# Routed mixture-of-experts layers around segmented local and global attention

A Trainium2 kernel in raw Bass, and a series of changes to it. Each change is traced through the code, then its result is given.

The kernel keeps 4096 tokens as 32 tiles of 128 rows in `xres` and gives each engine its own instruction program, ordered by hand-placed semaphores. The routing pass walks 16 pairs of tiles: the vector engine normalises into `xn`, the tensor engine transposes and forms gate logits in PSUM bank `RT`, the scalar engine copies to `xnt` and takes the exponential, and the vector engine selects six experts and computes slots. Pool scatters the finished `rows` into `dispatch_rows`, while a shared expert runs beside the routing in banks 0 to 3. Later passes run the experts over 224 blocks, sum the answers, and perform attention with a second routing pass interleaved into it. Counters such as `s.xn`, `s.xts`, `s.sel` and `s.scat` state how many tiles, pairs or transfers must be finished before a buffer or bank is used again.

## The inputs

The reference program's inputs, by name, type and shape:

~~~text
L0_attn_x: float32 [1, 4096, 256]
L0_attn_w_in_local: float32 [768, 256]
L0_attn_b_in_local: float32 [768]
L0_attn_w_out_local: float32 [256, 256]
L0_attn_b_out_local: float32 [256]
L0_attn_w_in_global: float32 [768, 256]
L0_attn_b_in_global: float32 [768]
L0_attn_w_out_global: float32 [256, 256]
L0_attn_b_out_global: float32 [256]
L0_ffn_gate_weight: float32 [32, 256]
L0_ffn_e_score_correction_bias: float32 [32]
L0_ffn_experts_gate_up: float32 [32, 256, 256]
L0_ffn_experts_down: float32 [32, 256, 128]
L0_ffn_shared_gate_w: float32 [256, 256]
L0_ffn_shared_up_w: float32 [256, 256]
L0_ffn_shared_down_w: float32 [256, 256]
~~~

## The kernel

This version passes the check below. Parts that the changes do not touch are left out, as marked.

~~~python
from contextlib import ExitStack
import numpy as np
import concourse.bass as bass
from concourse import mybir
F32 = mybir.dt.float32
I32 = mybir.dt.int32
U32 = mybir.dt.uint32
ALU = mybir.AluOpType
ACT = mybir.ActivationFunctionType
X_AXIS = mybir.AxisListType.X
P = 128
D = 256
KC = D // P
T = 4096
NT = T // P
E = 32
I = 128
SI = 256
TOPK = 6
NG = 8
GS = E // NG
TOPG = 4
SCALE = 2.5
HALF = 0.5
SEG = 64
NSEG = T // SEG
HL, HDL = 8, 32
HG, HDG = 4, 64
EPS = 1e-5
ROW = D + 2 * E
COL_W, COL_DEST = D, D + E
CAP = P + T
NOWHERE = 2 * T * TOPK
NB = 224
MAGIC = 0x5F3759DF
FILLER, CHOSEN = -3.0e38, 3.0e38
def positive(eng, sem, value):
    if isinstance(value, int) and value <= 0:
        return
    eng.wait_ge(sem, value)
# ... lines 41 to 46 left out
def visits(i, r, n, per):
    return per * (i // n) if isinstance(i, int) else i * (per // n) - (per // n) * r
def exists(i):
    return not isinstance(i, int) or 0 <= i < NT
def pair_exists(p):
    return not isinstance(p, int) or 0 <= p < NT // 2
def pairs_by_two(eng, body, last):
    body(0, 0)
    body(1, 1)
    with eng.Fori(1, NT // 4 - 1) as g:
        body(g * 2, 0)
        body(g * 2 + 1, 1)
    for p in range(NT // 2 - 2, last):
        body(p, p % 2)
# ... lines 61 to 65 left out
    def did(self, ins):
        ins.then_inc(self.sem, 1)
        self.n += 1
    def sync(self):
        self.eng.wait_ge(self.sem, self.base + self.n)
# ... lines 71 to 73 left out
def build(nc, x_in, gate_t, gate_bias, wgu_in, wdn_in, wsg_in, wsu_in, wsd_in,
          wi_l, bi_l, wo_l, bo_l, wi_g, bi_g, wo_g, bo_g, out):
    ctx = ExitStack()
    with ctx:
        def sb(name, shape, dt=F32):
            return ctx.enter_context(nc.sbuf_tensor(name, shape, dt))
        def sem(name):
            return ctx.enter_context(nc.semaphore(name))
        rows_dram = nc.dram_tensor("dispatch_rows", [E * CAP, ROW], F32).ap()
        answers_dram = nc.dram_tensor("answers", [T * TOPK, D], F32).ap()
        xnt_dram = nc.dram_tensor("normed_transposed", [NT, P, D], F32).ap()
# ... lines 85 to 152 left out
        PARTS = ((0, 4), (4, TOPK))
# ... lines 154 to 205 left out
        ps = ctx.enter_context(nc.psum_tensor("ps", [P, 8, 512], F32))
# ... lines 207 to 281 left out
        R = [RouteSems(n) for n in range(2)]
        X = [ExpertSems(n) for n in range(2)]
# ... lines 284 to 312 left out
        N_SMALL = 16 * 8
        N_SHARED = 16 * 3
        X_PIECES = (0, 4, 8, NT)
        def load_inputs(sp):
            x_tiles = x_in.rearrange("b (n p) d -> p (b n) d", p=P)
            for k in range(3):
                sp.dma_start(xres[:, X_PIECES[k]:X_PIECES[k + 1], :],
                             x_tiles[:, X_PIECES[k]:X_PIECES[k + 1], :]).then_inc(ld_x[k], 16)
                if k == 0:
                    sp.dma_start(wgate[:], gate_t.rearrange("(c p) e -> p c e", p=P)).then_inc(ld_gate, 16)
# ... lines 323 to 349 left out
        def sp_route(sp, s, more=None):
            def store(i, j):
                sp.wait_ge(s.xts, i + 1)
                sp.dma_start(xnt_dram[bass.ds(i, 1)].rearrange("a p d -> (a p) d"),
                             xnt[:, j, :]).then_inc(s.store[j], 16)
            def pair(p):
                if more:
                    more(p)
                else:
                    for j in range(2):
                        store(p * 2 + j, j)
# ... lines 361 to 369 left out
            def body(g, peeled):
                for q in range(4):
                    n = g * 4 + q
                    first = sp.value_load(itab[0:1, bass.ds(n + 2 * P, 1)], min_val=0, max_val=E * CAP - P)
                    if not peeled:
                        sp.wait_ge(s.tx, n - 3)
                        sp.wait_ge(s.pick, n * 2 - 6)
                    sp.dma_start(blk[:, q, :], rows_dram[bass.ds(first, P), :]).then_inc(s.ld[q], 16)
# ... lines 378 to 440 left out
            iota(iota_cap[:], [[CAP, E]], P, 0)
            iota(iota_thr[:], [[P, E]], 0, 0)
            iota(iota_blk[:], [[P, 2]], 0, 1)
            iota(tok6[:], [[TOPK * P, NT]], -1, TOPK)
            iota(magic[:], [[0, 1]], MAGIC, 0)
        N_CONST = 9
        def pool_route_fours(pool, s):
            def pair(p, q0):
                pool.wait_ge(s.slots, p + 1)
                pool.wait_ge(s.rx, p + 1)
                pool.sem_inc(s.take, 1)
                for m in range(2 * TOPK):
                    if m == 4 and pair_exists(p + 2):
                        pool.wait_ge(s.xn, p * 2 + 6)
                        pool.sem_inc(s.take, 1)
                    if m == 8 and pair_exists(p + 1):
                        pool.wait_ge(s.sel, p + 2)
                        pool.sem_inc(s.take, 1)
                    q, k = q0 + m // TOPK, m % TOPK
                    pool.indirect_dma_start(
                        out=rows_dram, out_offset=bass.IndirectOffsetOnAxis(ap=idx[:, q, k:k + 1], axis=0),
                        in_=rows[:, q, :], in_offset=None).then_inc(s.scat[q], 16)
            with pool.Fori(0, NT // 4 - 1) as g:
                pair(g * 2, 0)
                pair(g * 2 + 1, 2)
            for p in range(NT // 2 - 2, NT // 2):
                pair(p, 2 * (p % 2))
        def pool_route_paced(pool, s):
            def step_of(i, k):
                return ((a_s, i + 1), (a_o, i), (a_qk, i + 3), (a_out, i), (a_v, i + 2), (a_pt, i + 1))[k]
            def pair(p, q0):
                pool.wait_ge(s.slots, p + 1)
                pool.wait_ge(s.rx, p + 1)
                pool.sem_inc(s.take, 1)
                for t in range(2):
                    i = p * 2 + (6 + t)
                    for k in range(TOPK):
                        if exists(i):
                            event, value = step_of(i, k)
                            if not isinstance(value, int) or value <= NT:
                                pool.wait_ge(event, value)
                                pool.sem_inc(s.take, 1)
                        q = q0 + t
                        pool.indirect_dma_start(
                            out=rows_dram, out_offset=bass.IndirectOffsetOnAxis(ap=idx[:, q, k:k + 1], axis=0),
                            in_=rows[:, q, :], in_offset=None).then_inc(s.scat[q], 16)
# ... lines 487 to 500 left out
        def pool_sum(pool, s):
            for i in range(NT):
                two = sums_of[i % 3][1]
                pool.wait_ge(s.ans[1][i % 3], 16 * (i // 3 + 1))
                pool.tensor_tensor(two[:, 0:D], two[:, 0:D], two[:, D:], ALU.add).then_inc(s.pair, 1)
        def pool_combine(pool, s):
            def body(i, j):
                for k, sums in enumerate((two_sums[j][:, 0, :], two_sums[j][:, 1, :], third_sum[j])):
                    pool.wait_ge(s.red, i * 2 + (1 if k < 2 else 2))
                    if k:
                        pool.wait_ge(s.part, i * 3 + k)
                    pool.sem_inc(ppassed, 1)
                    pool.tensor_tensor(xtile(i), xtile(i), sums, ALU.add).then_inc(s.part, 1)
            by_pairs(pool, NT, body)
        QK, HD, VO, RT = 4, 5, 6, 7
        T2, OUT = 0, HD
        V0 = D
        RK_ATTEND = 1
        AFTER_S = P
        LG0, RK0 = 2 * P, 2 * P + 2 * E
        def mm(out_, lhs, rhs, start=True, stop=True):
            return nc.tensor.matmul(out_, lhs, rhs, start=start, stop=stop)
        def pe_route_t(pe, s, i, q):
            pe.wait_ge(s.xn, i + 1)
            positive(pe, s.xts, i)
            for c in range(KC):
                m = pe.transpose(ps[:, RT, c * P:(c + 1) * P], xn[:, q, c * P:(c + 1) * P], ident[:])
            m.then_inc(s.xt, 1)
        def pe_route_lg(pe, s, i, q):
            pe.wait_ge(s.xts, i + 1)
            j = q % 2
            for c in range(KC):
                m = mm(ps[:, RT, LG0 + j * E:LG0 + (j + 1) * E], xnt[:, j, c * P:(c + 1) * P], wgate[:, c, :],
                       start=(c == 0), stop=(c == KC - 1))
            if j == 1:
                m.then_inc(s.lg, 1)
        def pe_route_rk(pe, s, p, bank):
            pe.wait_ge(s.sel, p + 1)
            rk = lambda k, n: ps[:, bank, RK0 + k * E:RK0 + (k + n) * E]
            mm(rk(0, 3), before[:], sel[:], stop=False)
            mm(rk(1, 2), ones[:], sel[:, 0:1, :].to_broadcast([P, 2, E]), start=False, stop=False)
            mm(rk(2, 1), ones[:], sel[:, 1, :], start=False).then_inc(s.rk, 1)
        SHARED_GU, SHARED_DN = 0, 2
        def pe_shared_gu(pe, s, i, j):
            positive(pe, s.sh_h, i - 1)
            for k in range(4):
                for c in range(KC):
                    m = mm(ps[:, SHARED_GU + j, k * P:(k + 1) * P], wsgu[:, c, k * P:(k + 1) * P],
                           xnt[:, j, c * P:(c + 1) * P], start=(c == 0), stop=(c == KC - 1))
            m.then_inc(s.sh_gu, 1)
        def pe_shared_dn(pe, s, i, j):
            pe.wait_ge(s.sh_h, i + 1)
            positive(pe, s.sh_x, i - 1)
            for c in range(SI // P):
                m = mm(ps[:, SHARED_DN + j, 0:D], hsh[:, j, c * P:(c + 1) * P], wsd[:, c, :],
                       start=(c == 0), stop=(c == SI // P - 1))
            m.then_inc(s.sh_d, 1)
        def pe_route(pe, s):
            def transposed(p, k):
                if pair_exists(p):
                    for t in range(2):
                        if t == 0:
                            positive(pe, s.ex, p)
                        pe_route_t(pe, s, p * 2 + t, 2 * k + t)
                        pe_route_lg(pe, s, p * 2 + t, 2 * k + t)
            def gate_up(p):
                if pair_exists(p):
                    for t in range(2):
                        pe_shared_gu(pe, s, p * 2 + t, t)
            def body(p, k):
                transposed(p + 1, 1 - k)
                positive(pe, s.rkr, p)
                pe_route_rk(pe, s, p, VO)
                for t in range(2):
                    pe_shared_dn(pe, s, p * 2 + t, t)
                gate_up(p + 1)
            transposed(0, 0)
            pe.wait_ge(ld_shared, N_SHARED)
            gate_up(0)
            pairs_by_two(pe, body, NT // 2)
        def pe_table(pe, s):
            pe.wait_ge(s.cnt, 1)
            for k in range(4):
                m = mm(ps[:, 0, k * P:(k + 1) * P], ones[:], diag[:, k, :])
            for h in range(2):
                m = mm(ps[:, 1, h * P:(h + 1) * P], ones[:], diag_twice[:, h, :])
            m.then_inc(s.bc, 1)
        TX, GU, HT, DN = 0, 2, 4, 6
        def pe_experts(pe, s):
            now = [pe.alloc_register(f"expert_now{j}_{s.n}") for j in range(2)]
            old = [pe.alloc_register(f"expert_old{j}_{s.n}") for j in range(2)]
# ... lines 592 to 597 left out
            def tx(n, q):
                pe.wait_ge(s.ld[q], 16 * (n // 4 + 1) if isinstance(n, int) else n * 4 + (16 - 4 * q))
                for c in range(KC):
                    m = pe.transpose(ps[:, TX + q % 2, c * P:(c + 1) * P], blk[:, q, c * P:(c + 1) * P], ident[:])
                m.then_inc(s.tx, 1)
            def step(n, q, m=None):
# ... lines 604 to 621 left out
                if m is None or 1 <= n < NB + 1:
                    pe.wait_ge(s.h, n)
                    pe.transpose(ps[:, HT + 1 - j, 0:P], hb[:, 1 - j, :], ident[:]).then_inc(s.ht, 1)
                if m is None or n + 2 < NB:
                    tx(n + 2, (q + 2) % 4)
# ... lines 627 to 638 left out
        def pe_combine(pe, s):
            def gate_up(i, q):
                pe.wait_ge(s.xs[q], 16 * (i // 4 + 1) if isinstance(i, int) else i * 4 + (16 - 4 * q))
                for k in range(4):
                    for c in range(KC):
                        m = mm(ps[:, q % 2, k * P:(k + 1) * P], wsgu[:, c, k * P:(k + 1) * P],
                               xs[:, q, c * P:(c + 1) * P], start=(c == 0), stop=(c == KC - 1))
                m.then_inc(s.gu, 1)
# ... lines 647 to 663 left out
        def pe_sum(pe, s):
            def body(i, q):
                j = i % 3
                four = sums_of[j][0]
                pe.wait_ge(s.ans[0][j], 16 * (i // 3 + 1))
                positive(pe, s.sum, i - 3)
                for k in range(4):
                    m = mm(ps[:, q, 0:D], ident[:], four[:, k * D:(k + 1) * D], start=(k == 0), stop=(k == 3))
                m.then_inc(s.four, 1)
# ... lines 673 to 694 left out
            pe_t2(pe, 2)
            def last_means():
                pe.wait_ge(m_w, NT // 4)
                pe.wait_ge(a_xts, 4)
                mm(ps[:, EARLY, 0:NSEG], ones[:], minus_mean[:].rearrange("p n g -> p (n g)")).then_inc(g_p, 1)
                for i in range(NT - 4, NT):
                    m = mean(i)
# ... lines 702 to 704 left out
        GAT = 2 * P
        FIRST_K = VO
# ... lines 707 to 712 left out
        def pe_seg_qkv(pe):
            xg = lambda c: seg_t[:, c * NSEG:(c + 1) * NSEG]
            pe.wait_ge(g_v, 1)
            for m_ in range(4):
                for c in range(KC):
# ... lines 718 to 742 left out
        def pe_seg_turn(pe):
            pe.wait_ge(g_v, 6)
            for c in range(KC):
                m = pe.transpose(ps[:, GL, c * NSEG:(c + 1) * NSEG], red[0:NSEG, c * P:(c + 1) * P],
                                 ident[0:NSEG, 0:NSEG])
            m.then_inc(g_p, 1)
        def pe_seg_out(pe):
            pe.wait_ge(g_v, 7)
            for c in range(KC):
                m = mm(ps[0:NSEG, GL, D:2 * D], seg_ot[:, c * NSEG:(c + 1) * NSEG], wog[:, c, :],
                       start=(c == 0), stop=(c == KC - 1))
            m.then_inc(g_p, 1)
        def pe_late(pe):
            pe.wait_ge(g_v, 8)
            pe.wait_ge(late_s, 2)
            for t in range(2):
                m = mm(ps[:, GL, t * D:(t + 1) * D], late[t][:], glob[:])
            m.then_inc(late_p, 1)
        def pe_qk(pe, n, half, done, k, bank=QK):
            pe.wait_ge(a_xts, n)
            positive(pe, a_pts, done)
# ... lines 764 to 770 left out
        def pe_v(pe, i, n):
# ... lines 772 to 779 left out
            m.then_inc(a_v, 1)
        def pe_t2(pe, i, bank=T2, at_=AFTER_S):
            pe.wait_ge(a_xn, i + 1)
            positive(pe, a_ex, i - 3)
            positive(pe, a_xts, i)
            for c in range(KC):
                m = pe.transpose(ps[:, bank, at_ + c * P:at_ + (c + 1) * P], xn2[:, c * P:(c + 1) * P], ident[:])
            m.then_inc(a_xt, 1)
        def pe_out(pe, i):
# ... lines 789 to 797 left out
            else:
                if isinstance(i, int) and i == 2:
                    pe.wait_ge(g_v, 8)
                mm(ps[:, OUT, D:2 * D], selt[:], glob[:], start=False, stop=True).then_inc(a_out, 1)
        def pe_mix(pe, i, j):
# ... lines 803 to 812 left out
        def pe_attend(pe, i, j, k, between):
# ... lines 814 to 820 left out
            else:
                pe.wait_ge(a_xts, min(i + 4, NT) if isinstance(i, int) else i + 4)
            if isinstance(i, int) and i == 2:
                pe.wait_ge(g_v, 4)
            for c in range(2):
                for g in range(2):
# ... lines 827 to 858 left out
        def pe_pass_b(pe, s, last_means):
            def body(p, k):
                def first():
                    if pair_exists(p - 2):
                        pe.wait_ge(s.ex, p - 1)
                    pe_route_t(pe, s, p * 2 - 2, 2 * (1 - k))
                def ranks():
                    if pair_exists(p - 2):
                        pe.wait_ge(a_ex, min(p * 2 + 2, NT) if isinstance(p, int) else p * 2 + 2)
                        pe_route_rk(pe, s, p - 2, RK_ATTEND)
                def second():
                    pe_route_lg(pe, s, p * 2 - 2, 2 * (1 - k))
                    pe_route_t(pe, s, p * 2 - 1, 2 * (1 - k) + 1)
                def before_prob():
                    ranks()
                    if pair_exists(p - 1):
                        second()
                odd = {}
                odd["before prob"] = before_prob
                if pair_exists(p - 1):
                    odd["after v"] = first
                    odd["last"] = lambda: pe_route_lg(pe, s, p * 2 - 1, 2 * (1 - k) + 1)
                if pair_exists(p - 3):
                    pe.wait_ge(s.rkr, p - 2)
                if pair_exists(p):
                    even = {}
                    if isinstance(p, int) and p < 2:
                        even, more = beside[2 * p], beside[2 * p + 1]
                        odd = {place: (lambda a=odd.get(place), b=more.get(place): [f() for f in (a, b) if f])
                               for place in ("after scores", "after qk", "after v", "before prob", "last")}
                    pe_attend(pe, p * 2, 0, k, even)
                    pe_attend(pe, p * 2 + 1, 1, k, odd)
                else:
                    if p == NT // 2:
                        pe_mix(pe, NT - 1, 1)
                        pe_out(pe, NT - 1)
                    ranks()
                    if pair_exists(p - 1):
                        first()
                        second()
                        odd["last"]()
            beside = [{"after scores": lambda: pe_t2(pe, 3, EARLY, 0), "after qk": last_means,
                       "before prob": lambda: pe.wait_ge(g_v, 1)},
                      {"after scores": lambda: pe_seg_qkv(pe), "before prob": lambda: pe_seg_scores(pe)},
                      {"after scores": lambda: pe_seg_prob(pe), "after qk": lambda: pe_seg_mix(pe),
                       "after v": lambda: pe_seg_turn(pe), "before prob": lambda: pe_seg_out(pe),
                       "last": lambda: pe_late(pe)}, {}]
            pairs_by_two(pe, body, NT // 2 + 2)
        def act_route_xt(act, s, i, q):
            j = q % 2
            act.wait_ge(s.xt, i + 1)
            if s is R[0]:
                positive(act, s.sh_gu, i - 1)
            else:
                positive(act, s.store[j], visits(i, j, 2, 16))
            act.copy(xnt[:, j, :], ps[:, RT, 0:D]).then_inc(s.xts, 1)
        def act_route_ex(act, s, p):
            act.wait_ge(s.lg, p + 1)
            positive(act, s.sel, p)
            act.activation(ex[:], ps[:, RT, LG0:LG0 + 2 * E].rearrange("p (t e) -> p t e", t=2),
                           ACT.Exp, scale=-1.0).then_inc(s.ex, 1)
        def act_route_rows(act, s, p, k):
            for q in (2 * k, 2 * k + 1):
                positive(act, s.scat[q], visits(p, k, 2, 16 * TOPK))
            act.wait_ge(s.xn, p * 2 + 2)
            act.copy(rows[:, 2 * k:2 * k + 2, 0:D], xn[:, 2 * k:2 * k + 2, :]).then_inc(s.rx, 1)
        def act_route(act, s):
            def transposed(p, k):
                if pair_exists(p):
                    for t in range(2):
                        act_route_xt(act, s, p * 2 + t, 2 * k + t)
                    act_route_ex(act, s, p)
            def shared(p):
                for t in range(2):
                    act.wait_ge(s.sh_gu, p * 2 + t + 1)
                    positive(act, s.sh_h, p * 2 + t - 1)
                    act.activation(ssg[:, t, :], ps[:, SHARED_GU + t, 0:SI], ACT.Silu).then_inc(s.sh_sg, 1)
            def body(p, k):
                shared(p)
                transposed(p + 1, 1 - k)
                act_route_rows(act, s, p, k)
            transposed(0, 0)
            pairs_by_two(act, body, NT // 2)
        def act_experts(act, s):
            def xt_copy(n, j):
                act.wait_ge(s.tx, n + 1)
                positive(act, s.gu, n - 1)
                act.copy(xbt[:, j, :], ps[:, TX + j, 0:D]).then_inc(s.xt, 1)
            def step(n, j, m=None):
                if m is None or n < NB:
                    act.wait_ge(s.gu, n + 1)
                    positive(act, s.h, n - 1)
                    act.activation(sg[:, j, :], ps[:, GU + j, 0:I], ACT.Silu).then_inc(s.sg, 1)
                if m is None or n >= 1:
                    act.wait_ge(s.ht, n)
                    positive(act, s.d, n - 2)
                    act.copy(hbt[:, 1 - j, :], ps[:, HT + 1 - j, 0:P]).then_inc(s.hts, 1)
                if m is None or n + 2 < NB:
                    xt_copy(n + 2, j)
# ... lines 958 to 969 left out
            def body(i, j):
                act.wait_ge(s.gu, i + 1)
                positive(act, s.h, i - 1)
                act.activation(ssg[:, j, :], ps[:, j, 0:SI], ACT.Silu).then_inc(s.sg, 1)
# ... lines 974 to 982 left out
        def act_seg_exp(act):
            act.wait_ge(g_v, 4)
            act.activation(seg_sub[0:NSEG, 0:HG, :], seg_sub[0:NSEG, HG:2 * HG, :], ACT.Exp,
                           scale=float(HDG) ** -0.5).then_inc(g_a, 1)
        def act_v(act, i, j):
            act.wait_ge(a_v, i + 1)
            positive(act, a_o, i - 1)
            act.copy(vv[:, j, :], ps[:, VO, V0:V0 + D]).then_inc(a_vs, 1)
        def act_qk(act, p, half, k, bank=QK):
            act.wait_ge(a_qk, p * 2 + 1 + half)
            positive(act, a_s, p * 2 - 2 + 2 * half)
# ... lines 994 to 999 left out
        def act_heads(act, i):
            act.wait_ge(a_o, i + 1)
            positive(act, a_out, i)
            act.copy(ot.rearrange("p (c q) -> p c q", c=KC), ps[:, HD:VO + 1, 0:P]).then_inc(a_ots, 1)
            act.copy(selt[:].rearrange("s (g t) -> s g t", g=2),
                     ident[0:NSEG, bass.ds(i * 2, 2)].unsqueeze(2).to_broadcast([NSEG, 2, SEG])
                     ).then_inc(a_sel, 1)
        def act_xt(act, i, n, bank=T2, at_=AFTER_S):
            act.wait_ge(a_xt, i + 1)
            positive(act, a_v, i - 3)
            act.copy(rows_t(n), ps[:, bank, at_:at_ + D]).then_inc(a_xts, 1)
        def act_prob(act, i):
            act.wait_ge(a_pt, i + 1)
            positive(act, a_o, i)
            act.copy(pt.rearrange("p (g r) q -> p g (r q)", g=2), ps[:, QK:QK + 2, 0:4 * SEG]).then_inc(a_pts, 1)
        def act_attend(act, i, p, j, k, between):
            def turn(place):
# ... lines 1017 to 1040 left out
        def act_pass_b(act, s):
            def body(p, k):
                even, odd = {}, {}
                if isinstance(p, int) and p == 1:
                    even["first"] = lambda: act_seg_exp(act)
                if pair_exists(p - 2):
                    even["first"] = lambda: act_route_ex(act, s, p - 2)
                if pair_exists(p - 1):
                    odd["after v"] = lambda: act_route_xt(act, s, p * 2 - 2, 2 * (1 - k))
                def last():
                    if pair_exists(p - 1):
                        act_route_xt(act, s, p * 2 - 1, 2 * (1 - k) + 1)
                    if pair_exists(p - 2):
                        act_route_rows(act, s, p - 2, k)
                odd["last"] = last
                if pair_exists(p):
                    act_attend(act, p * 2, p, 0, k, even)
                    act_attend(act, p * 2 + 1, p, 1, k, odd)
                else:
                    act_route_ex(act, s, p - 2)
                    if p == NT // 2:
                        act_prob(act, NT - 1)
                        act_heads(act, NT - 1)
                        for t in range(2):
                            act_route_xt(act, s, p * 2 - 2 + t, 2 * (1 - k) + t)
                    act_route_rows(act, s, p - 2, k)
# ... lines 1067 to 1075 left out
            pairs_by_two(act, body, NT // 2 + 2)
        def inverse_root(st, var, y, a, b, steps=3):
            v = nc.vector
            st.then(v.tensor_scalar(a, var, EPS, None, ALU.add))
# ... lines 1080 to 1082 left out
        def seed(st, var, y, a, b):
            inverse_root(st, var, y, a, b, 0)
        def newton(st, y, a, b, steps):
            v = nc.vector
            for _ in range(steps):
                st.then(v.tensor_tensor(b, y, y, ALU.mult))
                st.then(v.scalar_tensor_tensor(out=b, in0=b, scalar=-0.5, in1=a, op0=ALU.mult, op1=ALU.mult))
                st.then(v.scalar_tensor_tensor(out=y, in0=b, scalar=1.5, in1=y, op0=ALU.add, op1=ALU.mult))
        def xtile(i):
            return xres[:, bass.ds(i, 1), :].rearrange("p a d -> p (a d)")
        def mean_of(i):
            return mv[:, bass.ds(i, 1), 0:1].rearrange("p a b -> p (a b)")
        def v_statistics(v, st, i, n, steps=3):
            st.sync()
            v.sem_inc(vpassed, 1)
            for t in range(n):
                st.did(v.bn_stats(stats4[:, t, :], xtile(i + t)))
            st.sync()
            v.sem_inc(vpassed, 1)
            for t in range(n):
                st.did(v.bn_aggr(mv4[:, t, :], stats4[:, t, :]))
            st.sync()
            inverse_root(st, mv4[:, 0:n, 1], rstd4[:, 0:n], newt[:, 0, 0:n], newt[:, 1, 0:n],
                         steps)
        def v_norm(v, s, p, k, at):
            positive(v, s.xt, p * 2 - 2)
            positive(v, s.rx, p - 1)
            for t in range(2):
                v.tensor_scalar(xn[:, 2 * k + t, :], xtile(p * 2 + t), mv4[:, at + t, 0:1],
                                rstd4[:, at + t:at + t + 1], ALU.subtract, ALU.mult).then_inc(s.xn, 1)
        def v_route_groups(v, st, s, p):
            def both(f):
                st.sync()
                v.sem_inc(vpassed, 1)
                for t in range(2):
                    st.did(f(t))
            v.wait_ge(s.ex, p + 1)
            st.then(v.tensor_scalar(ex[:], ex[:], 1.0, None, ALU.add))
            st.then(v.reciprocal(sc[:], ex[:]))
            st.then(v.tensor_tensor(sfc[:], sc[:], gbias[:].unsqueeze(1).to_broadcast([P, 2, E]), ALU.add))
            st.did(v.tensor_reduce(gmax[:, :, 0:NG], sfc[:].rearrange("p t (g e) -> p t g e", g=NG), X_AXIS, ALU.max))
            both(lambda t: v.max(out=gtop[:, t, :], in_=gmax[:, t, 0:NG]))
            st.sync()
            st.did(v.memset(gtop[:, :, TOPG:], FILLER))
            both(lambda t: v.match_replace(out=grep[:, t, :], in_to_replace=gtop[:, t, :], in_values=gmax[:, t, :],
                                           imm_value=CHOSEN))
            st.sync()
            for t in range(2):
                st.did(v.scalar_tensor_tensor(
                    out=msk[:, t, 0:E].rearrange("p (g e) -> p g e", g=NG),
                    in0=grep[:, t, 0:NG].unsqueeze(2).to_broadcast([P, NG, GS]), scalar=CHOSEN,
                    in1=sfc[:, t, :].rearrange("p (g e) -> p g e", g=NG), op0=ALU.is_equal, op1=ALU.mult))
        def v_route_six(v, st, s, p):
            def both(f):
                st.sync()
# ... lines 1138 to 1146 left out
            v.tensor_scalar(sel[:, 0:2, :], mrep[:, :, 0:E], CHOSEN, None, ALU.is_equal).then_inc(s.sel, 1)
        def v_route_ranks(v, st, s, p, bank):
            v.wait_ge(s.rk, p + 1)
            st.then(v.tensor_tensor(slot[:], ps[:, bank, RK0:RK0 + 2 * E].rearrange("p (t e) -> p t e", t=2),
                                    base[:].unsqueeze(1).to_broadcast([P, 2, E]), ALU.add))
            v.tensor_tensor(base[:], ps[:, bank, RK0 + 2 * E:RK0 + 3 * E], base[:], ALU.add).then_inc(s.rkr, 1)
        def v_route_weights(v, st, s, p, k):
            two = slice(2 * k, 2 * k + 2)
            v.wait_ge(s.sel, p + 1)
            st.did(v.tensor_tensor(cw[:], sc[:], sel[:, 0:2, :], ALU.mult))
            for t in range(2):
                st.did(v.tensor_tensor_scan(nth[:, t, :], ones[:, 0:E], sel[:, t, :], 0.0, ALU.mult, ALU.add))
            st.sync()
            for q in (2 * k, 2 * k + 1):
                positive(v, s.scat[q], visits(p, k, 2, 16 * TOPK))
            st.did(v.tensor_reduce(csum[:, 0, :], cw[:], X_AXIS, ALU.add))
            for t in range(2):
                st.did(v.tensor_scalar(rows[:, 2 * k + t, COL_DEST:ROW], nth[:, t, :],
                                       tok6[:, bass.ds(p * 2 + t, 1)], None, ALU.add))
            st.sync()
            st.then(v.tensor_scalar(csum[:, 1, :], csum[:, 0, :], 1e-20, None, ALU.add))
            st.then(v.reciprocal(csum[:, 2, :], csum[:, 1, :]))
            st.did(v.scalar_tensor_tensor(out=rows[:, two, COL_W:COL_W + E], in0=cw[:], scalar=SCALE * HALF,
                                          in1=csum[:, 2, :].unsqueeze(2).to_broadcast([P, 2, E]),
                                          op0=ALU.mult, op1=ALU.mult))
        def v_route_slots(v, st, s, p, k):
            v.wait_ge(s.rkr, p + 1)
            st.then(v.tensor_tensor(slotm[:], sel[:, 0:2, :], slot[:], ALU.mult))
            v.sem_inc(vpassed, 1)
            for t in range(2):
                m = v.max(out=idx[:, 2 * k + t, :], in_=slotm[:, t, :])
            m.then_inc(s.slots, 1)
        def v_pairs(v, st, body, last, steps, rest=2):
            body(0, 0)
            body(1, 1)
# ... lines 1182 to 1191 left out
        ROUTE_STEPS = 27
        def v_route(v, st, s):
            st.then(v.tensor_copy(base[:], iota_cap[:]))
            def statistics(p):
                if pair_exists(p):
                    v_statistics(v, st, p * 2, 4)
            def hidden(p):
                for t in range(2):
                    v.wait_ge(s.sh_sg, p * 2 + t + 1)
                    positive(v, s.sh_d, p * 2 + t - 1)
                    v.tensor_tensor(hsh[:, t, :], ssg[:, t, :], ps[:, SHARED_GU + t, SI:2 * SI],
                                    ALU.mult).then_inc(s.sh_h, 1)
            def add_shared(p):
                for t in range(2):
                    v.wait_ge(s.sh_d, p * 2 + t + 1)
                    v.scalar_tensor_tensor(out=xtile(p * 2 + t), in0=ps[:, SHARED_DN + t, 0:D], scalar=HALF,
                                           in1=xtile(p * 2 + t), op0=ALU.mult, op1=ALU.add).then_inc(s.sh_x, 1)
            def body(p, k):
                if pair_exists(p + 1):
                    v_norm(v, s, p + 1, 1 - k, 2 - 2 * k)
                v_route_groups(v, st, s, p)
                v_route_six(v, st, s, p)
                hidden(p)
                v_route_ranks(v, st, s, p, VO)
                v_route_weights(v, st, s, p, k)
                v_route_slots(v, st, s, p, k)
                add_shared(p)
                if isinstance(p, int) and p < 2:
                    v.wait_ge(ld_x[p + 1], 16)
                if k == 0:
                    statistics(p + 2)
            v.wait_ge(ld_x[0], 16)
            statistics(0)
            v_norm(v, s, 0, 0, 0)
            v.wait_ge(ld_gate, 32)
            v_pairs(v, st, body, NT // 2, 2 * ROUTE_STEPS + 20)
        def v_table(v, st, r, s):
            cnt, nb, cum = tbl[:, 0, :], tbl[:, 1, :], tbl[:, 2, :]
            st.then(v.tensor_tensor(cnt, base[:], iota_cap[:], ALU.subtract))
            st.then(v.tensor_tensor(cmp_[:], cnt.unsqueeze(2).to_broadcast([P, E, E]),
                                    iota_thr[:].unsqueeze(1).to_broadcast([P, E, E]), ALU.is_gt))
            st.then(v.tensor_reduce(nb, cmp_[:], X_AXIS, ALU.add))
            st.then(v.tensor_tensor_scan(cum, ones[:, 0:E], nb, 0.0, ALU.mult, ALU.add))
            for h in range(2):
                ge, start = tbl[:, 3, :], tbl[:, 4, :]
                ecol, scol, fcol = (tcol[:, 3 * h + k:3 * h + k + 1] for k in range(3))
                lcol = tcol[:, 8 + h:9 + h]
# ... lines 1239 to 1264 left out
        def v_experts(v, st, s):
            start = st.base + st.n
            st.rebase(start)
            def pick(n, q):
                v.wait_ge(s.ld[q], 16 * (n // 4 + 1) if isinstance(n, int) else n * 4 + (16 - 4 * q))
                positive(v, s.pick, n * 2)
                positive(v, s.h, n - 3)
# ... lines 1272 to 1307 left out
        def v_sum(v, st, s):
            def own(i):
                v.wait_ge(s.pair, i + 1)
                v.tensor_tensor(xtile(i), sums_of[i % 3][1][:, 0:D], xtile(i), ALU.add).then_inc(s.own, 1)
            def stats_of(i):
                v.wait_ge(s.sum, i + 1)
# ... lines 1314 to 1337 left out
            def final(i, q):
                v.wait_ge(s.own, i + 1)
                v.wait_ge(s.four, i + 1)
                v.tensor_tensor(xtile(i), ps[:, q, 0:D], xtile(i), ALU.add).then_inc(s.sum, 1)
            def body(g, q):
                i = g * 4 + q
                done, turn = (g - 1, q - 1) if q else (g - 2, 3)
                if exists(i):
                    if exists(i - 2):
                        stats_of(i - 2)
                    own(i)
                    if i in (12, 14):
                        v_xn2(v, (i - 12) // 2)
                    if exists(i - 2):
                        finish_stats((q + 2) % 4)
                    if exists(i - 1):
                        final(i - 1, (q + 3) % 4)
                elif i == NT:
                    v_xn2(v, 2)
                    stats_of(NT - 2)
                    finish_stats(2)
                if 0 <= done < NT // 4:
                    roots(done, turn)
                if i == NT:
                    final(NT - 1, 3)
                    v_xn2(v, 3)
                    stats_of(NT - 1)
                    finish_stats(3)
# ... lines 1366 to 1383 left out
        def v_combine(v, st, s):
            def hidden(i, j):
                v.wait_ge(s.sg, i + 1)
                positive(v, s.d, i - 1)
# ... lines 1388 to 1393 left out
            def body(i, q):
                j = q % 2
                if exists(i + 1):
                    hidden(i + 1, 1 - j)
                v.wait_ge(s.ans[0][j], 16 + visits(i, j, 2, 16))
                positive(v, s.part, i * 3 - 4)
                a = ans[:, j, :].rearrange("p (k d) -> p k d", k=TOPK)
                v.tensor_tensor(two_sums[j], a[:, 0:2, :], a[:, 2:4, :], ALU.add).then_inc(s.red, 1)
                v.wait_ge(s.ans[1][j], 16 + visits(i, j, 2, 16))
                positive(v, s.part, i * 3 - 3)
                v.tensor_tensor(third_sum[j], a[:, 4, :], a[:, 5, :], ALU.add).then_inc(s.red, 1)
                if exists(i - 1):
                    final(i - 1, (q + 3) % 4)
# ... lines 1407 to 1414 left out
            final(NT - 1, 3)
        def v_seg_means(v, st):
            v.wait_ge(g_p, 1)
            st.then(v.tensor_copy(seg_v[:, 0:NSEG], ps[:, EARLY, 0:NSEG]))
            v.wait_ge(g_p, 2)
            v.tensor_tensor(seg_t.rearrange("p (c s) -> p c s", c=KC),
                            ps[:, MEANS, 0:KC * NSEG].rearrange("p (c s) -> p c s", c=KC),
                            seg_v[:, 0:NSEG].unsqueeze(1).to_broadcast([P, KC, NSEG]), ALU.add).then_inc(g_v, 1)
        def v_seg_qkv(v):
            v.wait_ge(g_p, 3)
            v.tensor_tensor(seg_qk, ps[:, GL, 0:4 * NSEG].rearrange("p (m t) -> p m t", m=4),
                            big[:, 0:4].unsqueeze(2).to_broadcast([P, 4, NSEG]), ALU.add).then_inc(g_v, 1)
            v.tensor_copy(seg_v[0:NSEG, :], ps[0:NSEG, GL, D:2 * D]).then_inc(g_v, 1)
        def v_seg_scores(v, st):
            v.wait_ge(g_p, 4)
# ... lines 1430 to 1432 left out
            v.tensor_tensor(seg_sub[0:NSEG, HG:2 * HG, :].rearrange("p (c r) k -> p r c k", c=2), sview,
                            mview.unsqueeze(3).to_broadcast([NSEG, 2, 2, NSEG]), ALU.subtract).then_inc(g_v, 1)
        def v_seg_prob(v, st):
            v.wait_ge(g_p, 5)
            v.tensor_copy(seg_pt[0:NSEG, :, :],
                          ps[0:NSEG, GL, 0:HG * NSEG].rearrange("p (h q) -> p h q", h=HG)).then_inc(g_v, 1)
            st.then(v.tensor_reduce(seg_den[:], seg_sub[0:NSEG, 0:HG, :], X_AXIS, ALU.add))
            st.then(v.reciprocal(seg_rden[:], seg_den[:]))
        def v_seg_mix(v):
            v.wait_ge(g_p, 6)
            v.tensor_tensor(red[0:NSEG, :].rearrange("p (h d) -> p h d", h=HG),
                            ps[0:NSEG, GL, D:2 * D].rearrange("p (h d) -> p h d", h=HG),
                            seg_rden[:].unsqueeze(2).to_broadcast([NSEG, HG, HDG]), ALU.mult).then_inc(g_v, 1)
        def v_seg_turn(v):
            v.wait_ge(g_p, 7)
            v.tensor_copy(seg_ot, ps[:, GL, 0:KC * NSEG]).then_inc(g_v, 1)
        def v_seg_out(v):
            v.wait_ge(g_p, 8)
            v.tensor_tensor(glob[:], ps[0:NSEG, GL, D:2 * D], glob[:], ALU.add).then_inc(g_v, 1)
        def v_late(v, st):
            v.wait_ge(late_p, 1)
# ... lines 1454 to 1460 left out
        def v_out(v, i):
            v.wait_ge(a_out, i + 1)
            v.tensor_tensor(xtile(i), ps[:, OUT, D:2 * D], xtile(i), ALU.add).then_inc(a_x2, 1)
        def v_attend(v, st, i, between):
            def turn(place):
# ... lines 1466 to 1485 left out
        def v_pass_b(v, st, s, last_roots):
            def body(p, k):
                even, odd = {}, {}
                def statistics():
                    v.wait_ge(a_x2, p * 2)
                    v_statistics(v, st, p * 2 - 2, 2, 1)
# ... lines 1492 to 1503 left out
                    odd["last"] = slots
                def middle():
                    if pair_exists(p - 1):
                        normed()
                    if pair_exists(p - 2):
                        v_route_six(v, st, s, p - 2)
                odd["after max"] = middle
                if isinstance(p, int) and p == 0:
                    def roots_and_rows():
                        last_roots()
                        v_xn2(v, 4)
                    even["after max"] = roots_and_rows
                    even["after out"] = lambda: v_seg_means(v, st)
                    odd["after max"] = lambda: v_seg_qkv(v)
                    odd["after prob"] = lambda: v_seg_scores(v, st)
                if isinstance(p, int) and p == 1:
                    def out_and_late():
                        v_seg_out(v)
                        v_late(v, st)
                        statistics()
                    even["after max"] = lambda: v_seg_prob(v, st)
                    even["after out"] = lambda: v_seg_mix(v)
                    even["after prob"] = lambda: v_seg_turn(v)
                    even["last"] = out_and_late
                if pair_exists(p):
# ... lines 1529 to 1608 left out
def kernel(L0_attn_x, L0_attn_w_in_local, L0_attn_b_in_local, L0_attn_w_out_local, L0_attn_b_out_local,
# ... lines 1610 to 1634 left out
    args = [nc.dram_tensor(n, a.shape, F32, kind="ExternalInput").ap() for n, a in arrays.items()]
    args.append(nc.dram_tensor("out", L0_attn_x.shape, F32, kind="ExternalOutput").ap())
# ... lines 1637 to 1640 left out
~~~

## The check

Each version is built for the chip and then run in the instruction-level simulator with its race detector on. The run must end, and the outputs must be finite and agree with the reference within bounds. A version can fail by a data race (a PSUM bank conflict among them), a semaphore race, a deadlock, NaN or inf, wrong values, a read of memory that it has not written, or a refusal by the build. The simulator fills memory that was never written with NaN and refuses most reads of bytes that still belong to an earlier tile.

## Change 1, to the kernel above

This one passes the check and is taken as given; a later change starts from it.

~~~diff
--- before.py
+++ after.py
@@ -904,14 +904,14 @@
                        "after v": lambda: pe_seg_turn(pe), "before prob": lambda: pe_seg_out(pe),
                        "last": lambda: pe_late(pe)}, {}]
             pairs_by_two(pe, body, NT // 2 + 2)
-        def act_route_xt(act, s, i, q):
+        def act_route_xt(act, s, i, q, bank=RT):
             j = q % 2
             act.wait_ge(s.xt, i + 1)
             if s is R[0]:
                 positive(act, s.sh_gu, i - 1)
             else:
                 positive(act, s.store[j], visits(i, j, 2, 16))
-            act.copy(xnt[:, j, :], ps[:, RT, 0:D]).then_inc(s.xts, 1)
+            act.copy(xnt[:, j, :], ps[:, bank, 0:D]).then_inc(s.xts, 1)
         def act_route_ex(act, s, p):
             act.wait_ge(s.lg, p + 1)
             positive(act, s.sel, p)
~~~

## Change 2, on top of change 1

~~~diff
--- before.py
+++ after.py
@@ -450,7 +450,7 @@
                 pool.wait_ge(s.rx, p + 1)
                 pool.sem_inc(s.take, 1)
                 for m in range(2 * TOPK):
-                    if m == 4 and pair_exists(p + 2):
+                    if m == 4 and pair_exists(p + 2) and not (isinstance(p, int) and p == 0):
                         pool.wait_ge(s.xn, p * 2 + 6)
                         pool.sem_inc(s.take, 1)
                     if m == 8 and pair_exists(p + 1):
@@ -460,11 +460,7 @@
                     pool.indirect_dma_start(
                         out=rows_dram, out_offset=bass.IndirectOffsetOnAxis(ap=idx[:, q, k:k + 1], axis=0),
                         in_=rows[:, q, :], in_offset=None).then_inc(s.scat[q], 16)
-            with pool.Fori(0, NT // 4 - 1) as g:
-                pair(g * 2, 0)
-                pair(g * 2 + 1, 2)
-            for p in range(NT // 2 - 2, NT // 2):
-                pair(p, 2 * (p % 2))
+            pairs_by_two(pool, lambda p, k: pair(p, 2 * k), NT // 2)
         def pool_route_paced(pool, s):
             def step_of(i, k):
                 return ((a_s, i + 1), (a_o, i), (a_qk, i + 3), (a_out, i), (a_v, i + 2), (a_pt, i + 1))[k]
@@ -520,11 +516,12 @@
         LG0, RK0 = 2 * P, 2 * P + 2 * E
         def mm(out_, lhs, rhs, start=True, stop=True):
             return nc.tensor.matmul(out_, lhs, rhs, start=start, stop=stop)
-        def pe_route_t(pe, s, i, q):
+        def pe_route_t(pe, s, i, q, bank=RT):
             pe.wait_ge(s.xn, i + 1)
-            positive(pe, s.xts, i)
+            if bank == RT:
+                positive(pe, s.xts, i)
             for c in range(KC):
-                m = pe.transpose(ps[:, RT, c * P:(c + 1) * P], xn[:, q, c * P:(c + 1) * P], ident[:])
+                m = pe.transpose(ps[:, bank, c * P:(c + 1) * P], xn[:, q, c * P:(c + 1) * P], ident[:])
             m.then_inc(s.xt, 1)
         def pe_route_lg(pe, s, i, q):
             pe.wait_ge(s.xts, i + 1)
@@ -541,6 +538,7 @@
             mm(rk(1, 2), ones[:], sel[:, 0:1, :].to_broadcast([P, 2, E]), start=False, stop=False)
             mm(rk(2, 1), ones[:], sel[:, 1, :], start=False).then_inc(s.rk, 1)
         SHARED_GU, SHARED_DN = 0, 2
+        FIRST_RT = SHARED_DN + 1
         def pe_shared_gu(pe, s, i, j):
             positive(pe, s.sh_h, i - 1)
             for k in range(4):
@@ -568,15 +566,29 @@
                     for t in range(2):
                         pe_shared_gu(pe, s, p * 2 + t, t)
             def body(p, k):
+                if isinstance(p, int) and p == 0:
+                    pe_route_rk(pe, s, p, VO)
+                    pe_shared_gu(pe, s, 1, 1)
+                    transposed(1, 1 - k)
+                    for t in range(2):
+                        pe_shared_dn(pe, s, t, t)
+                    gate_up(1)
+                    pe.wait_ge(s.rkr, 1)
+                    pe_route_rk(pe, s, 1, VO)
+                    return
                 transposed(p + 1, 1 - k)
-                positive(pe, s.rkr, p)
-                pe_route_rk(pe, s, p, VO)
+                if not (isinstance(p, int) and p == 1):
+                    pe.wait_ge(s.rkr, p)
+                    pe_route_rk(pe, s, p, VO)
                 for t in range(2):
                     pe_shared_dn(pe, s, p * 2 + t, t)
                 gate_up(p + 1)
-            transposed(0, 0)
+            pe_route_t(pe, s, 0, 0)
+            pe_route_t(pe, s, 1, 1, FIRST_RT)
+            pe_route_lg(pe, s, 0, 0)
+            pe_route_lg(pe, s, 1, 1)
             pe.wait_ge(ld_shared, N_SHARED)
-            gate_up(0)
+            pe_shared_gu(pe, s, 0, 0)
             pairs_by_two(pe, body, NT // 2)
         def pe_table(pe, s):
             pe.wait_ge(s.cnt, 1)
@@ -934,10 +946,17 @@
                     positive(act, s.sh_h, p * 2 + t - 1)
                     act.activation(ssg[:, t, :], ps[:, SHARED_GU + t, 0:SI], ACT.Silu).then_inc(s.sh_sg, 1)
             def body(p, k):
-                shared(p)
-                transposed(p + 1, 1 - k)
-                act_route_rows(act, s, p, k)
-            transposed(0, 0)
+                if isinstance(p, int) and p == 0:
+                    act_route_rows(act, s, p, k)
+                    shared(p)
+                    transposed(p + 1, 1 - k)
+                else:
+                    shared(p)
+                    transposed(p + 1, 1 - k)
+                    act_route_rows(act, s, p, k)
+            act_route_xt(act, s, 0, 0)
+            act_route_xt(act, s, 1, 1, FIRST_RT)
+            act_route_ex(act, s, 0)
             pairs_by_two(act, body, NT // 2)
         def act_experts(act, s):
             def xt_copy(n, j):
@@ -1092,11 +1111,11 @@
             return xres[:, bass.ds(i, 1), :].rearrange("p a d -> p (a d)")
         def mean_of(i):
             return mv[:, bass.ds(i, 1), 0:1].rearrange("p a b -> p (a b)")
-        def v_statistics(v, st, i, n, steps=3):
+        def v_statistics(v, st, i, n, steps=3, at=0):
             st.sync()
             v.sem_inc(vpassed, 1)
             for t in range(n):
-                st.did(v.bn_stats(stats4[:, t, :], xtile(i + t)))
+                st.did(v.bn_stats(stats4[:, at + t, :], xtile(i + t)))
             st.sync()
             v.sem_inc(vpassed, 1)
             for t in range(n):
@@ -1216,13 +1235,12 @@
                 v_route_weights(v, st, s, p, k)
                 v_route_slots(v, st, s, p, k)
                 add_shared(p)
-                if isinstance(p, int) and p < 2:
-                    v.wait_ge(ld_x[p + 1], 16)
                 if k == 0:
                     statistics(p + 2)
             v.wait_ge(ld_x[0], 16)
-            statistics(0)
+            v_statistics(v, st, 0, 2)
             v_norm(v, s, 0, 0, 0)
+            v_statistics(v, st, 2, 2, at=2)
             v.wait_ge(ld_gate, 32)
             v_pairs(v, st, body, NT // 2, 2 * ROUTE_STEPS + 20)
         def v_table(v, st, r, s):
~~~

The change reorders the first pairs in `pe_route` and `act_route`, adds bank `FIRST_RT`, splits the opening statistics using `at`, removes `ld_x` waits and peels the Pool loop. Two things are to be checked: whether `mv4` and `rstd4` columns 2 and 3 describe tiles 2 and 3 when `v_norm` reads them, and whether every statistics read of `xres` follows its `ld_x` piece.

`v_statistics(v, st, 0, 2)` runs with `at=0` and fills columns 0 and 1 of `stats4`, `mv4` and `rstd4`; `v_norm(v, s, 0, 0, 0)` reads those of `mv4` and `rstd4`. The second call, with `at=2`, puts `bn_stats` of tiles 2 and 3 in `stats4` columns 2 and 3. Its `bn_aggr(mv4[:, t, :], stats4[:, t, :])` has no `at`: with t = 0 and 1 it aggregates tiles 0 and 1 again into `mv4` columns 0 and 1, and `inverse_root` receives `mv4[:, 0:n, 1]` and `rstd4[:, 0:n]` with n = 2.

`v_pairs` opens with `body(0, 0)`, whose first call is `v_norm(v, s, 1, 1, 2)`. Both of its `positive` values are 0, so it does not wait. It reads `mv4[:, 2, 0:1]`, while both statistics calls wrote columns 0 and 1 only: the read takes memory never written.

A second fault stands behind it. `X_PIECES` puts tiles 8 to 31 under `ld_x[2]`, and `statistics(4)` reads tiles 8 to 11 without the deleted wait. That call comes after `body(0, 0)`, so the `mv4` read is met first.

Verdict: it reads memory that it has not written, or goes out of bounds.

Result: the version read memory that it had not written, or went out of bounds.

~~~text
RuntimeError: Attempt to read data for sbuf tensor mv4 (id: 37) accessed memory that's uninitialized
~~~

## Change 3, to the kernel above

This one passes the check and is taken as given; a later change starts from it.

~~~diff
--- before.py
+++ after.py
@@ -460,11 +460,7 @@
                     pool.indirect_dma_start(
                         out=rows_dram, out_offset=bass.IndirectOffsetOnAxis(ap=idx[:, q, k:k + 1], axis=0),
                         in_=rows[:, q, :], in_offset=None).then_inc(s.scat[q], 16)
-            with pool.Fori(0, NT // 4 - 1) as g:
-                pair(g * 2, 0)
-                pair(g * 2 + 1, 2)
-            for p in range(NT // 2 - 2, NT // 2):
-                pair(p, 2 * (p % 2))
+            pairs_by_two(pool, lambda p, k: pair(p, 2 * k), NT // 2)
         def pool_route_paced(pool, s):
             def step_of(i, k):
                 return ((a_s, i + 1), (a_o, i), (a_qk, i + 3), (a_out, i), (a_v, i + 2), (a_pt, i + 1))[k]
@@ -520,11 +516,12 @@
         LG0, RK0 = 2 * P, 2 * P + 2 * E
         def mm(out_, lhs, rhs, start=True, stop=True):
             return nc.tensor.matmul(out_, lhs, rhs, start=start, stop=stop)
-        def pe_route_t(pe, s, i, q):
+        def pe_route_t(pe, s, i, q, bank=RT):
             pe.wait_ge(s.xn, i + 1)
-            positive(pe, s.xts, i)
+            if bank == RT:
+                positive(pe, s.xts, i)
             for c in range(KC):
-                m = pe.transpose(ps[:, RT, c * P:(c + 1) * P], xn[:, q, c * P:(c + 1) * P], ident[:])
+                m = pe.transpose(ps[:, bank, c * P:(c + 1) * P], xn[:, q, c * P:(c + 1) * P], ident[:])
             m.then_inc(s.xt, 1)
         def pe_route_lg(pe, s, i, q):
             pe.wait_ge(s.xts, i + 1)
~~~

## Change 4, on top of change 3

~~~diff
--- before.py
+++ after.py
@@ -450,7 +450,7 @@
                 pool.wait_ge(s.rx, p + 1)
                 pool.sem_inc(s.take, 1)
                 for m in range(2 * TOPK):
-                    if m == 4 and pair_exists(p + 2):
+                    if m == 4 and pair_exists(p + 2) and not (isinstance(p, int) and p == 0):
                         pool.wait_ge(s.xn, p * 2 + 6)
                         pool.sem_inc(s.take, 1)
                     if m == 8 and pair_exists(p + 1):
@@ -538,6 +538,7 @@
             mm(rk(1, 2), ones[:], sel[:, 0:1, :].to_broadcast([P, 2, E]), start=False, stop=False)
             mm(rk(2, 1), ones[:], sel[:, 1, :], start=False).then_inc(s.rk, 1)
         SHARED_GU, SHARED_DN = 0, 2
+        FIRST_RT = SHARED_DN + 1
         def pe_shared_gu(pe, s, i, j):
             positive(pe, s.sh_h, i - 1)
             for k in range(4):
@@ -565,15 +566,29 @@
                     for t in range(2):
                         pe_shared_gu(pe, s, p * 2 + t, t)
             def body(p, k):
+                if isinstance(p, int) and p == 0:
+                    pe_route_rk(pe, s, p, VO)
+                    pe_shared_gu(pe, s, 1, 1)
+                    transposed(1, 1 - k)
+                    for t in range(2):
+                        pe_shared_dn(pe, s, t, t)
+                    gate_up(1)
+                    pe.wait_ge(s.rkr, 1)
+                    pe_route_rk(pe, s, 1, VO)
+                    return
                 transposed(p + 1, 1 - k)
-                positive(pe, s.rkr, p)
-                pe_route_rk(pe, s, p, VO)
+                if not (isinstance(p, int) and p == 1):
+                    pe.wait_ge(s.rkr, p)
+                    pe_route_rk(pe, s, p, VO)
                 for t in range(2):
                     pe_shared_dn(pe, s, p * 2 + t, t)
                 gate_up(p + 1)
-            transposed(0, 0)
+            pe_route_t(pe, s, 0, 0)
+            pe_route_t(pe, s, 1, 1, FIRST_RT)
+            pe_route_lg(pe, s, 0, 0)
+            pe_route_lg(pe, s, 1, 1)
             pe.wait_ge(ld_shared, N_SHARED)
-            gate_up(0)
+            pe_shared_gu(pe, s, 0, 0)
             pairs_by_two(pe, body, NT // 2)
         def pe_table(pe, s):
             pe.wait_ge(s.cnt, 1)
@@ -901,14 +916,14 @@
                        "after v": lambda: pe_seg_turn(pe), "before prob": lambda: pe_seg_out(pe),
                        "last": lambda: pe_late(pe)}, {}]
             pairs_by_two(pe, body, NT // 2 + 2)
-        def act_route_xt(act, s, i, q):
+        def act_route_xt(act, s, i, q, bank=RT):
             j = q % 2
             act.wait_ge(s.xt, i + 1)
             if s is R[0]:
                 positive(act, s.sh_gu, i - 1)
             else:
                 positive(act, s.store[j], visits(i, j, 2, 16))
-            act.copy(xnt[:, j, :], ps[:, RT, 0:D]).then_inc(s.xts, 1)
+            act.copy(xnt[:, j, :], ps[:, bank, 0:D]).then_inc(s.xts, 1)
         def act_route_ex(act, s, p):
             act.wait_ge(s.lg, p + 1)
             positive(act, s.sel, p)
@@ -931,10 +946,17 @@
                     positive(act, s.sh_h, p * 2 + t - 1)
                     act.activation(ssg[:, t, :], ps[:, SHARED_GU + t, 0:SI], ACT.Silu).then_inc(s.sh_sg, 1)
             def body(p, k):
-                shared(p)
-                transposed(p + 1, 1 - k)
-                act_route_rows(act, s, p, k)
-            transposed(0, 0)
+                if isinstance(p, int) and p == 0:
+                    act_route_rows(act, s, p, k)
+                    shared(p)
+                    transposed(p + 1, 1 - k)
+                else:
+                    shared(p)
+                    transposed(p + 1, 1 - k)
+                    act_route_rows(act, s, p, k)
+            act_route_xt(act, s, 0, 0)
+            act_route_xt(act, s, 1, 1, FIRST_RT)
+            act_route_ex(act, s, 0)
             pairs_by_two(act, body, NT // 2)
         def act_experts(act, s):
             def xt_copy(n, j):
@@ -1089,18 +1111,18 @@
             return xres[:, bass.ds(i, 1), :].rearrange("p a d -> p (a d)")
         def mean_of(i):
             return mv[:, bass.ds(i, 1), 0:1].rearrange("p a b -> p (a b)")
-        def v_statistics(v, st, i, n, steps=3):
+        def v_statistics(v, st, i, n, steps=3, at=0):
             st.sync()
             v.sem_inc(vpassed, 1)
             for t in range(n):
-                st.did(v.bn_stats(stats4[:, t, :], xtile(i + t)))
+                st.did(v.bn_stats(stats4[:, at + t, :], xtile(i + t)))
             st.sync()
             v.sem_inc(vpassed, 1)
             for t in range(n):
-                st.did(v.bn_aggr(mv4[:, t, :], stats4[:, t, :]))
+                st.did(v.bn_aggr(mv4[:, at + t, :], stats4[:, at + t, :]))
             st.sync()
-            inverse_root(st, mv4[:, 0:n, 1], rstd4[:, 0:n], newt[:, 0, 0:n], newt[:, 1, 0:n],
-                         steps)
+            which = slice(at, at + n)
+            inverse_root(st, mv4[:, which, 1], rstd4[:, which], newt[:, 0, which], newt[:, 1, which], steps)
         def v_norm(v, s, p, k, at):
             positive(v, s.xt, p * 2 - 2)
             positive(v, s.rx, p - 1)
@@ -1204,6 +1226,29 @@
                     v.scalar_tensor_tensor(out=xtile(p * 2 + t), in0=ps[:, SHARED_DN + t, 0:D], scalar=HALF,
                                            in1=xtile(p * 2 + t), op0=ALU.mult, op1=ALU.add).then_inc(s.sh_x, 1)
             def body(p, k):
+                if isinstance(p, int) and p == 0:
+                    v_norm(v, s, 1, 1, 2)
+                    v_route_groups(v, st, s, 0)
+                    v_route_six(v, st, s, 0)
+                    v_route_weights(v, st, s, 0, 0)
+                    v_route_ranks(v, st, s, 0, VO)
+                    v_route_slots(v, st, s, 0, 0)
+                    hidden(0)
+                    v.wait_ge(ld_x[1], 16)
+                    statistics(2)
+                    v_norm(v, s, 2, 0, 0)
+                    v_route_groups(v, st, s, 1)
+                    v_route_six(v, st, s, 1)
+                    v_route_weights(v, st, s, 1, 1)
+                    v_route_ranks(v, st, s, 1, VO)
+                    v_route_slots(v, st, s, 1, 1)
+                    add_shared(0)
+                    return
+                if isinstance(p, int) and p == 1:
+                    hidden(1)
+                    add_shared(1)
+                    v.wait_ge(ld_x[2], 16)
+                    return
                 if pair_exists(p + 1):
                     v_norm(v, s, p + 1, 1 - k, 2 - 2 * k)
                 v_route_groups(v, st, s, p)
~~~

The change reorders the first two pairs' routing on the tensor, scalar and vector engines, uses bank `FIRST_RT` for tile 1, and skips one Pool wait for pair 0. Two things are to be checked: whether the new orders of waits on `s.sel`, `s.rkr`, `s.sh_h` and `s.ex` contain no cycle, and whether `FIRST_RT` is copied by `act_route_xt` before `pe_shared_dn` writes it.

The tensor engine's opening needs `s.xn` 2 and `s.xts` 2 and gives `s.lg` 1 and `s.sh_gu` 1; the scalar engine answers with `s.ex` 1. The vector engine then raises `s.sel` 1, `pe_route_rk` for pair 0 gives `s.rk` 1, and `v_route_ranks` gives `s.rkr` 1. `pe_shared_gu(pe, s, 1, 1)` asks for `s.sh_h` 0, so it emits no wait; `shared(0)` and `hidden(0)` bring `s.sh_h` to 2.

`transposed(1, 1 - k)` needs `s.ex` 1 and `s.xn` 4, the latter from `v_norm(v, s, 1, 1, 2)`, already issued. Its `s.lg` 2 yields `s.ex` 2, and the vector engine raises `s.sel` 2. The down products and `gate_up(1)` need `s.sh_h` 2; the next rank needs `s.rkr` 1 and `s.sel` 2. In `body(1, 1)` the tensor engine needs `s.ex` 2, `s.xn` 6 from `v_norm(v, s, 2, 0, 0)`, `s.sh_h` 4 from `hidden(1)` and `s.sh_x` 2 from `add_shared(0)`; `hidden(1)` needs `s.sh_d` 2 from the first down products and `s.sh_sg` 4, which `shared(1)` gives after `gate_up(1)`. Each value comes from an earlier step in this sequence, so no cycle closes.

`FIRST_RT` is 2 + 1 = 3, the bank of `SHARED_DN + j` for j = 1. The copy of tile 1 raises `s.xts` to 2. `pe_route_lg(pe, s, 1, 1)` waits for that 2 on the tensor engine, ahead of every `pe_shared_dn`, so bank 3 has been read before it is rewritten.

Verdict: it passes the check.

Result: the version passed the check.

## Change 5, on top of change 4

~~~diff
--- before.py
+++ after.py
@@ -450,7 +450,7 @@
                 pool.wait_ge(s.rx, p + 1)
                 pool.sem_inc(s.take, 1)
                 for m in range(2 * TOPK):
-                    if m == 4 and pair_exists(p + 2) and not (isinstance(p, int) and p == 0):
+                    if m == 4 and pair_exists(p + 2):
                         pool.wait_ge(s.xn, p * 2 + 6)
                         pool.sem_inc(s.take, 1)
                     if m == 8 and pair_exists(p + 1):
@@ -1258,13 +1258,12 @@
                 v_route_weights(v, st, s, p, k)
                 v_route_slots(v, st, s, p, k)
                 add_shared(p)
-                if isinstance(p, int) and p < 2:
-                    v.wait_ge(ld_x[p + 1], 16)
                 if k == 0:
                     statistics(p + 2)
             v.wait_ge(ld_x[0], 16)
-            statistics(0)
+            v_statistics(v, st, 0, 2)
             v_norm(v, s, 0, 0, 0)
+            v_statistics(v, st, 2, 2, at=2)
             v.wait_ge(ld_gate, 32)
             v_pairs(v, st, body, NT // 2, 2 * ROUTE_STEPS + 20)
         def v_table(v, st, r, s):
~~~

The change restores Pool's `s.xn` wait for pair 0, removes the general body's `ld_x` waits, and splits the opening statistics into two calls around `v_norm`. Two things are to be checked: whether `s.xn` reaches 6 without scatters that Pool issues after that wait, and whether `mv4` and `rstd4` columns 2 and 3 describe tiles 2 and 3 when pair 1 is normalised.

Pool's pair 0 issues four scatters and then waits for `s.xn` 6. Increments 5 and 6 come from `v_norm(v, s, 2, 0, 0)` in the vector engine's `body(0, 0)`, which asks for `s.xt` 2 and `s.rx` 1. Before it, `v_route_weights(v, st, s, 0, 0)` asks `s.scat` for `visits(0, 0, 2, 96)` = 0, which `positive` drops. `act_route_rows` for pair 0 drops the same zero and raises `s.rx` after `s.xn` 2. So `s.xn` reaches 6 without any scatter, and Pool goes on.

The second statistics call has `at=2`. `bn_stats` and `bn_aggr` use columns 2 and 3 for `xtile(2)` and `xtile(3)`, and `which` is 2:4 for `mv4` and `rstd4`. `v_norm(v, s, 1, 1, 2)` opens `body(0, 0)` and reads those columns for tiles 2 and 3; `statistics(2)` overwrites them only later in that body.

Tiles 0 to 3 lie in the piece guarded by `ld_x[0]`. The deleted general waits were limited to p < 2, where both bodies return earlier after their own `ld_x[1]` and `ld_x[2]` waits.

Verdict: it passes the check.

Result: the version passed the check.
